# A change to a kernel

A Trainium2 kernel in raw Bass for eight cores. Each change is traced through the code before it is run; then its result is given, and at the end why.

## The inputs

From the reference program:

~~~python
kernel_name = 'mk_decoder_preln_d2_seqx_r8_5d44d4'
~~~

The reference program's inputs, by name, type and shape, before any split over the cores:

~~~text
x: float32 [128, 64, 128]
ctx_1024: float32 [128, 64, 128]
L0_attn_Wq: float32 [128, 128]
L0_attn_Wk: float32 [128, 128]
L0_attn_Wv: float32 [128, 128]
L0_attn_Wo: float32 [128, 128]
L0_xattn_igate_w: float32 [8, 384]
L0_xattn_igate_b: float32 [8]
L0_xattn_fgate_w: float32 [8, 384]
L0_xattn_fgate_b: float32 [8]
L0_xattn_ln_scale: float32 [128]
L0_ffn_gate_w: float32 [8, 128]
L0_ffn_W1: float32 [8, 192, 128]
L0_ffn_W2: float32 [8, 128, 96]
L0_ffn_Ws1: float32 [384, 128]
L0_ffn_Ws2: float32 [128, 192]
L1_attn_ln_gamma: float32 [128]
L1_attn_ln_beta: float32 [128]
L1_attn_Wq: float32 [128, 128]
L1_attn_bq: float32 [128]
L1_attn_Wk: float32 [128, 128]
L1_attn_bk: float32 [128]
L1_attn_Wv: float32 [128, 128]
L1_attn_bv: float32 [128]
L1_attn_Wo: float32 [128, 128]
L1_attn_bo: float32 [128]
L1_xattn_Wq: float32 [128, 128]
L1_xattn_bq: float32 [128]
L1_xattn_Wk: float32 [128, 128]
L1_xattn_bk: float32 [128]
L1_xattn_Wv: float32 [128, 128]
L1_xattn_bv: float32 [128]
L1_xattn_Wo: float32 [128, 128]
L1_xattn_bo: float32 [128]
L1_ffn_wg1: float32 [128, 32]
L1_ffn_bg1: float32 [32]
L1_ffn_wg2: float32 [32, 40]
L1_ffn_bg2: float32 [40]
L1_ffn_We: float32 [20, 128, 128]
L1_ffn_be: float32 [20, 128]
~~~

## The kernel

This version passes the check below. Parts that the changes do not touch are left out, as marked.

~~~python
import concourse.bass as bass
from concourse import mybir
from contextlib import ExitStack
fp32 = mybir.dt.float32
bf16 = mybir.dt.bfloat16
ALU = mybir.AluOpType
ACT = mybir.ActivationFunctionType
AX = mybir.AxisListType
CORES = 8
P = 128
SEQ = 64
BPT = P // SEQ
D = 128
LN_EPS = 1e-5
TG = 2
NB = TG * BPT
TOK = TG * P
def only(n, count):
    return (n,) if 0 <= n < count else ()
class Stage:
    pass
class Bank:
    def __init__(self, ap):
        self.ap, self.left = ap, None
    def claim(self, pe):
        if self.left:
            pe.wait_ge(*self.left)
class Idle:
    def __init__(self, g):
        self.zeros, self.set = g.sb("idle_zeros", [P, P], bf16), g.sem("idle_set")
    def setup_pool(self, pool):
        pool.memset(self.zeros[:, :], 0.0).then_inc(self.set, 1)
    def work(self, pe, bank, count):
        bank.claim(pe)
        for _ in range(count):
            pe.matmul(bank.ap, self.zeros[:, :], self.zeros[:, :].unsqueeze(1).to_broadcast([P, 4, P]), start=True, stop=True)
class Tables:
    EXP_LN, SILU, GELU = "natural_log_exp_and_others", "silu_and_others", "gelu_and_others"
    def __init__(self):
        self.now = None
    def use(self, act, name):
        if self.now != name:
            act.preload_act_table_set(name)
        self.now = name
class LayerNorm:
    def __init__(self, g, name, tiles, by_pool=(), twice=False):
        self.eps, self.tables, self.by_pool, self.twice = g.ln_eps, g.tables, by_pool, twice
        self.roots_of = 2 if twice else 1
        if by_pool:
            self.v, self.halves = (g.sb(f"{name}_{k}", [P, self.roots_of, TG]) for k in ("shifted", "halves"))
            self.halves_set = g.sem(name + "_halves_set")
        self.st = g.sb(name + "_st", [P, tiles, 6])
        self.mv = g.sb(name + "_mv", [P, tiles, 2])
        self.log = g.sb(name + "_log", [P, self.roots_of, tiles])
        self.rstd = g.sb(name + "_rstd", [P, self.roots_of, tiles])
        self.step, self.root_step = g.sem(name + "_step"), g.sem(name + "_root_step")
        self.seen = self.rooted = 0
    def setup_pool(self, pool):
        if self.by_pool:
            pool.memset(self.halves[:, :, :], -0.5).then_inc(self.halves_set, 1)
    def statistics(self, dve, tiles):
        for n, rows in tiles:
            dve.bn_stats(self.st[:, n, :], rows).then_inc(self.step, 1)
        for k, (n, rows) in enumerate(tiles):
            dve.wait_ge(self.step, 2 * TG * self.seen + k + 1)
            dve.bn_aggr(self.mv[:, n, :], self.st[:, n, :]).then_inc(self.step, 1)
        self.seen += 1
    def roots(self, act, first):
        q = slice(first, first + TG)
        while self.rooted in self.by_pool:
            self.rooted += 1
        self.tables.use(act, Tables.EXP_LN)
        act.wait_ge(self.step, 2 * TG * (self.rooted + 1))
        act.activation(self.log[:, 0, q], self.mv[:, q, 1], ACT.Ln, bias=self.eps[:, 0:1]).then_inc(self.root_step, 1)
        if self.twice:
            act.activation(self.log[:, 1, q], self.mv[:, q, 1], ACT.Ln, bias=self.eps[:, 1:2], scale=1.0 + LN_EPS).then_inc(self.root_step, 1)
        act.wait_ge(self.root_step, self.steps_before(self.rooted) + self.roots_of)
        act.activation(self.rstd[:, :, q], self.log[:, :, q], ACT.Exp, scale=-0.5).then_inc(self.root_step, 1)
        self.rooted += 1
    def powers(self, pool, first, call):
        q = slice(first, first + TG)
        v = self.v
        step = self.steps_before(call)
        pool.wait_ge(self.step, 2 * TG * (call + 1))
        pool.tensor_scalar(v[:, 0, :], self.mv[:, q, 1], LN_EPS, None, ALU.add).then_inc(self.root_step, 1)
        if self.twice:
            pool.tensor_scalar(v[:, 1, :], self.mv[:, q, 1], 1.0 + LN_EPS, LN_EPS * LN_EPS, ALU.mult, ALU.add).then_inc(self.root_step, 1)
        pool.wait_ge(self.halves_set, 1)
        pool.wait_ge(self.root_step, step + self.roots_of)
        pool.tensor_tensor(self.rstd[:, :, q], v[:, :, :], self.halves[:, :, :], ALU.pow).then_inc(self.root_step, 1)
    def steps_before(self, call):
        return (self.roots_of + 1) * call
    def wait_roots(self, dve, j):
        dve.wait_ge(self.root_step, self.steps_before(j + 1))
    def mean(self, n):
        return self.mv[:, n, 0:1]
    def scale(self, n):
        return self.rstd[:, 0, n:n + 1]
def group_rows(g, j):
    return [(n, g.x[:, n, :]) for n in range(TG * j, TG * j + TG)]
def linear_attention(g):
    HD = 8
    NH = D // HD
    KVW = D + NH
    EVERY = 2
    NORM, PROJECT, ROPE, SUMS, OUT, WEIGH, FINAL, ADD = 1, 2, 3, 4, 5, 6, 7, 8
    N = g.tiles // TG
    BY_DVE = 2
# ... lines 109 to 120 left out
    at = g.sb("la_at", [P, TG, D])
    atT = g.sb("la_atT", [D, TOK])
    qkv_b, kv_b, o_b, y_b = g.main[0:TG], g.main[2:2 + TG], g.main[4], g.main[5]
    xnT_b, qT_b = g.front
# ... lines 125 to 134 left out
    s.x_ready = lambda j: (x_new, j + 1)
    s.added = lambda j: EVERY * j + ADD
    def group(t, lag):
        return only((t - lag) // EVERY, N) if (t - lag) % EVERY == 0 else ()
    def setup_pool(pool):
        pool.memset(vo[:, :, :, :], 0.0).then_inc(ones_set, 1)
        pool.wait_ge(ones_set, 1)
        for b in range(BPT):
            pool.memset(vo[SEQ * b:SEQ * b + SEQ, :, b, D:KVW], 1.0).then_inc(ones_set, 1)
        pool.wait_ge(ones_set, 1 + BPT)
    def normalise(engine, t, groups):
        for j in group(t, NORM):
            if j in groups:
                ln.wait_roots(engine, j)
                if j >= 1:
                    engine.wait_ge(xnT_ready, j)
                for k in range(TG):
                    engine.tensor_scalar(xn[:, k, :], g.x[:, TG * j + k, :], ln.mean(TG * j + k), ln.scale(TG * j + k),
                                         ALU.subtract, ALU.mult).then_inc(xn_done, 1)
    def pe(pe, t):
        for j in group(t, PROJECT):
            pe.wait_ge(xnT_done, j + 1)
            for k in range(TG):
                qkv_b[k].claim(pe)
                mm = pe.matmul(qkv_ps[:, k, :], xnT[:, P * k:P * k + P], wqkv[:, :], start=True, stop=True)
                qkv_b[k].left = (v_done, BPT * (j + 1))
            mm.then_inc(qkv_done, 1)
        for j in group(t, SUMS):
            pe.wait_ge(qk_done, j + 1)
            qT_b.claim(pe)
            for k in range(TG):
                mm = pe.transpose(qT_ps[:, P * k:P * k + P], qk[:, k, 0:D], g.ident[:, :])
            mm.then_inc(qT_ready, 1)
            qT_b.left = (qT_done, j + 1)
            pe.wait_ge(v_done, BPT * (j + 1))
            if j == 0:
                pe.wait_ge(ones_set, 1 + BPT)
            for k in range(TG):
                kv_b[k].claim(pe)
                mm = pe.matmul(kv_ps[:, k, :, :], qk[:, k, D:2 * D], vo[:, k, :, :], start=True, stop=True)
                kv_b[k].left = (kvm_done, j + 1)
            mm.then_inc(kv_sum, 1)
        for j in group(t, FINAL):
            pe.wait_ge(atT_done, j + 1)
            if j == 0:
                pe.wait_ge(g.early, 16 * g.EARLY)
            y_b.claim(pe)
            for k in range(TG):
                mm = pe.matmul(y_ps[:, D * k:D * k + D], atT[:, P * k:P * k + P], wo[:, :], start=True, stop=True)
            mm.then_inc(y_done, 1)
            y_b.left = (x_new, j + 1)
        for j in group(t, NORM):
            pe.wait_ge(xn_done, TG * j + TG)
            xnT_b.claim(pe)
            for k in range(TG):
                mm = pe.transpose(xnT_ps[:, P * k:P * k + P], xn[:, k, :], g.ident[:, :])
            mm.then_inc(xnT_ready, 1)
            xnT_b.left = (xnT_done, j + 1)
        for j in group(t, OUT):
            pe.wait_ge(qT_done, j + 1)
            pe.wait_ge(kvm_done, j + 1)
            o_b.claim(pe)
            for k in range(TG):
                for h in range(BPT):
                    r = slice(SEQ * h, SEQ * h + SEQ)
                    mm = pe.matmul(o_ps[r, k, :], qT[:, P * k + SEQ * h:P * k + SEQ * h + SEQ], kvm[:, k, h, :], start=True, stop=True)
            mm.then_inc(o_done, 1)
            o_b.left = (at_done, j + 1)
        for j in group(t, WEIGH):
            pe.wait_ge(at_done, j + 1)
            y_b.claim(pe)
            for k in range(TG):
                mm = pe.transpose(y_ps[:, P * k:P * k + P], at[:, k, :], g.ident[:, :])
            mm.then_inc(atT_ready, 1)
            y_b.left = (atT_done, j + 1)
    def act(act, t):
        for j in group(t, FINAL):
# ... lines 212 to 234 left out
        for j in group(t, ROPE):
            act.wait_ge(ones_set, 1 + BPT)
            act.wait_ge(rope_ab, 2 * j + 2)
            if j >= 1:
# ... lines 239 to 242 left out
    def pool(pool, t):
        normalise(pool, t, range(BY_DVE, N))
        for j in group(t, ROPE):
            pool.wait_ge(rope_ab, 2 * j + 2)
            av = ra[:, :, :].rearrange("p t (n two) -> p (t n) two", two=2)
            bv = rb[:, :, :].rearrange("p t (n two) -> p (t n) two", two=2)
            pool.tensor_tensor(av, av, bv[:, :, ::-1], ALU.add).then_inc(rope_sum, 1)
# ... lines 250 to 286 left out
def mlstm(g, x_ready):
    N, ROWS = g.tiles // TG, g.tiles * BPT
    NH, HD = 8, 16
    HP = NH // 2
    VW = HD + 1
    BANKS = 4
    IDLE = 2
    STEPS = dict(stats=9, roots=8, k_turn=8, norm=7, k_copy=7, q_turn=6, q_copy=5, gates=4, masks=4, logs=3, scans=2, args=1,
                 floor_turn=1, floor_exp=0, values=0)
    FIRST_STEPS = {**STEPS, **dict(stats=6, roots=6, k_turn=7, norm=5, k_copy=6, q_turn=5, q_copy=4)}
    SECOND_STEPS = {**STEPS, **dict(stats=8)}
    EXP, WEIGH, VALUES = 1, 2, 3
    LAST = NB + VALUES
# ... lines 300 to 320 left out
    row_b, out_b = g.main[0:BANKS], g.main[4:6]
    f0, f1 = g.front
# ... lines 323 to 333 left out
    VB_SET = 1 + 4
    s.x_ready = lambda j: (x_new, j + 1)
    s.prep = FIRST_STEPS["stats"]
    by_row = lambda m: m.rearrange("p (b t) -> p b t", b=NB)
    def prepared(t, step):
        steps = lambda j: FIRST_STEPS if j == 0 else SECOND_STEPS if j == 1 else STEPS
        return [j for j in range(N) if t == NB * j - steps(j)[step]]
    def setup_pool(pool):
        ln_h.setup_pool(pool)
        pool.memset(vB[:, :, :, :, :, :], 0.0).then_inc(vB_set, 1)
        pool.wait_ge(vB_set, 1)
        for u in range(2):
            for h2 in range(2):
                pool.memset(vB[SEQ * h2:SEQ * h2 + SEQ, u, :, :, h2, HD:VW], 1.0).then_inc(vB_set, 1)
        pool.wait_ge(vB_set, VB_SET)
# ... lines 349 to 435 left out
            ln.roots(act, TG * j)
        for j in only((t - LAST - 1) // NB, N - 1) if (t - LAST - 1) % NB == 0 else ():
            ln_h.roots(act, 0)
    def pe(pe, t):
        for r in only(t, ROWS):
            j, u, b, bank = r // NB, r // NB % 2, r % NB, row_b[r % BANKS]
            if b == 0:
                pe.wait_ge(qG_done, HP * j + HP)
                pe.wait_ge(kE_done, 2 * j + 2)
                pe.wait_ge(argL_done, 2 * j + 2)
                pe.wait_ge(argR_done, HP * j + HP)
            g.idle.work(pe, bank, IDLE)
            pe.matmul(s_ps[r % BANKS], kE[:, u, b, :, :], qG[:, u, :, SEQ * b:SEQ * b + SEQ], start=True, stop=True)
            pe.matmul(e_ps[r % BANKS], argL[:, u, b, :, :], argR[:, u, b, :, :], start=True, stop=False)
            pe.matmul(e_ps[r % BANKS], g.ident16[:, :], causal[:, :].unsqueeze(1).to_broadcast([P, HP, SEQ]),
                      start=False, stop=True).then_inc(scores_ready, 1)
            bank.left = (c_done, r + 1)
        for r in only(t - VALUES, ROWS):
            j, u, b, n = r // NB, r // NB % 2, r % NB, r // BPT
            q = slice(SEQ * (r % BPT), SEQ * (r % BPT) + SEQ)
            pe.wait_ge(c_done, r + 1)
            if b == 0:
                pe.wait_ge(vB_done, 2 * j + 2)
            if r % BPT == 0:
                out_b[n % 2].claim(pe)
            for hp in range(HP):
                mm = pe.matmul(out_ps[n % 2][q, 2 * VW * hp:2 * VW * hp + 2 * VW], cT[:, r % BANKS, hp, :],
                               vB[:, u, b, hp, :, :], start=True, stop=True)
            mm.then_inc(pv_done, 1)
            out_b[n % 2].left = (h_done, 2 * j + 2)
        for j in prepared(t, "floor_turn"):
            pe.wait_ge(gate_step, j * 6 + 6)
            f0.claim(pe)
            for k in range(TG):
                mm = pe.transpose(fl_ps[:, k, :], floor[:, P * k:P * k + P], g.ident[0:NH, 0:NH])
            mm.then_inc(fl_ready, 1)
            f0.left = (fl_done, j + 1)
        for j in prepared(t, "gates"):
            if j == 0:
                pe.wait_ge(casts_done, 2)
                pe.wait_ge(g.mid, 16)
            pe.wait_ge(qT_done, j + 1)
            pe.wait_ge(kT_done, j + 1)
            f0.claim(pe)
            pe.matmul(gate_ps[0:40, :], wg[:, 0, :], qT[:, :], start=True, stop=False)
            pe.matmul(gate_ps[0:40, :], wgc[:, :], kT[:, :], start=False, stop=True).then_inc(gates_ready, 1)
            f0.left = (gate_step, j * 6 + 4)
        for j in prepared(t, "q_turn"):
            pe.wait_ge(q_done, TG * j + TG)
            f1.claim(pe)
            for k in range(TG):
                mm = pe.transpose(qT_ps[:, P * k:P * k + P], q_tok[:, k, :], g.ident[:, :])
            mm.then_inc(qT_in_ps, 1)
            f1.left = (qT_done, j + 1)
        for j in prepared(t, "k_turn"):
            if j == 0:
                pe.wait_ge(g.ctx_in, 16 * g.CTX_LOADS)
            f1.claim(pe)
            for k in range(NB):
                mm = pe.transpose(kT_ps[:, SEQ * k:SEQ * k + SEQ], g.ctx_rows[0:SEQ, NB * j + k, :], g.ident[0:SEQ, 0:SEQ])
            mm.then_inc(kT_in_ps, 1)
            f1.left = (kT_done, j + 1)
# ... lines 498 to 513 left out
    def dve(dve, t):
# ... lines 515 to 534 left out
        for j in prepared(t, "stats"):
            dve.wait_ge(*x_ready(j))
            ln.statistics(dve, group_rows(g, j))
            if j == 0:
# ... lines 539 to 566 left out
            if j >= 1:
                dve.wait_ge(fl_ready, j)
            dve.wait_ge(gate_step, j * 6 + 5)
            dve.tensor_tensor(floor[:, :], cs[:, :], cm[:, :], ALU.add).then_inc(gate_step, 1)
    s.pe, s.act, s.pool, s.dve, s.setup_pool = pe, act, pool, dve, setup_pool
    return s
def router(g, name, hidden, x_ready):
    if hidden:
        ROOTS, NORM, TURN, COPY, HIDDEN, GELU, LOGITS, BEST, EXP, SECOND, WEIGHTS = 0, 1, 1, 2, 2, 3, 3, 4, 4, 5, 6
    else:
        ROOTS, NORM, TURN, COPY, LOGITS, BEST, EXP, SECOND, WEIGHTS = 1, 2, 3, 4, 5, 6, 7, 7, 8
    N, EVERY = g.tiles // TG, 4
    BG = 1
    BT, BTOK = BG * TG, BG * TOK
    POOL_NORMS = 0 if hidden else N
    E = 20 if hidden else 8
    F = 32
    s = Stage()
    ln = LayerNorm(g, name + "_ln", g.tiles, by_pool=() if hidden else [N - 1])
    wgate, first = g.c[name + "_gate"], g.c[name + "_first"]
    if hidden:
# ... lines 588 to 599 left out
    f0, f1 = g.front
    tr_ps = f0.ap[:, 0:TOK]
    h_b, lg_b = (f0, f0) if hidden else (None, f1)
# ... lines 603 to 611 left out
    def group(t, lag):
        return only((t - lag) // EVERY, N) if (t - lag) % EVERY == 0 else ()
    def block(t, lag):
        return [j // BG for j in group(t, lag) if j % BG == BG - 1]
    def normalise(engine, t, groups):
        for j in group(t, NORM):
            if j in groups:
                ln.wait_roots(engine, j)
                if j >= 1:
                    engine.wait_ge(tr_ready, j)
                for k in range(TG):
                    n = TG * j + k
                    engine.tensor_scalar(xn[:, k, :], g.x[:, n, :], ln.mean(n), ln.scale(n),
                                         ALU.subtract, ALU.mult).then_inc(xn_done, 1)
    def pe(pe, t):
        for j in group(t, TURN):
            pe.wait_ge(xn_done, TG * j + TG)
            f0.claim(pe)
            for k in range(TG):
                mm = pe.transpose(tr_ps[:, P * k:P * k + P], xn[:, k, :], g.ident[:, :])
            mm.then_inc(tr_ready, 1)
            f0.left = (xT_done, j + 1)
        if hidden:
            for b in block(t, HIDDEN):
                if b == 0:
                    pe.wait_ge(g.last, 16)
                pe.wait_ge(*s.xT_ready(BG * b + BG - 1))
                h_b.claim(pe)
                pe.matmul(h_b.ap[0:F, 0:BTOK], wg1, xT[:, BTOK * b:BTOK * b + BTOK], start=True, stop=True).then_inc(h_ready, 1)
                h_b.left = (h_done, b + 1)
        for b in block(t, LOGITS):
            if hidden:
                pe.wait_ge(h_done, b + 1)
            else:
                if b == 0:
                    pe.wait_ge(g.mid, 16)
                pe.wait_ge(*s.xT_ready(BG * b + BG - 1))
            lg_b.claim(pe)
            for k in range(BT):
                mm = pe.matmul(lg_ps[:, k, :], hT[:, P * k:P * k + P] if hidden else xT[:, BTOK * b + P * k:BTOK * b + P * k + P],
                               wgate, start=True, stop=True)
            mm.then_inc(lg_ready, 1)
            lg_b.left = (lg_done, b + 1)
    def act_first(act, t):
        for j in group(t, COPY):
            act.wait_ge(tr_ready, j + 1)
            act.activation(xT[:, TOK * j:TOK * j + TOK], tr_ps, ACT.Copy).then_inc(xT_done, 1)
# ... lines 659 to 673 left out
    def pool(pool, t):
        normalise(pool, t, range(POOL_NORMS))
        for j in group(t, ROOTS):
            if j in ln.by_pool:
                ln.powers(pool, TG * j, j)
    def then(dve, op):
        steps[0] += 1
        op.then_inc(top_step, 1)
        dve.wait_ge(top_step, steps[0])
    def dve_first(dve, t):
        for b in block(t, WEIGHTS):
            dve.wait_ge(ex_done, b + 1)
            then(dve, dve.tensor_reduce(den[:, :], ex[:, :, :], AX.X, ALU.add))
            then(dve, dve.reciprocal(den[:, :], den[:, :]))
            then(dve, dve.tensor_tensor(pick[:, 0, :, :], pick[:, 0, :, :], ex[:, :, :], ALU.mult))
            dve.tensor_tensor(rw[:, BT * b:BT * b + BT, 0:E], pick[:, 0, :, :], over_experts(den[:, :]),
                              ALU.mult).then_inc(rw_done, 1)
            dve.wait_ge(rw_done, b + 1)
    def dve(dve, t):
        def best(k, src):
            then(dve, dve.tensor_tensor(eq[:, :, :], src[:, :, :], over_experts(top[:, k, :]), ALU.is_equal))
            then(dve, dve.tensor_tensor_scan(flat(pre[:, :, :]), flat(first), flat(eq[:, :, :]), 0.0, ALU.mult, ALU.add))
            then(dve, dve.scalar_tensor_tensor(out=pick[:, k, :, :], in0=pre[:, :, :], scalar=1.0, in1=eq[:, :, :],
                                          op0=ALU.is_equal, op1=ALU.mult))
        normalise(dve, t, range(POOL_NORMS, N))
        for j in group(t, 0):
            dve.wait_ge(*x_ready(j))
            ln.statistics(dve, group_rows(g, j))
        for b in block(t, BEST):
# ... lines 703 to 720 left out
def silu_experts(g, router, x_ready):
    N, E, UNITS = g.tiles // TG, 8, 8
    SILU, HIDDEN, WEIGHT, WEIGH, DOWN, HB = 1, 2, 3, 4, 5, 4
    OUT = UNITS + DOWN
    PARTS = [slice(32 * k, 32 * k + E + 1) for k in range(3)]
    PARTS_END = PARTS[2].stop
    CASTS = (-24, -22, -20)
    UP = 3
# ... lines 729 to 738 left out
    up_b, b_b, out_b = g.main[0:UP], g.main[3:5], g.main[5]
    f0 = g.front[0]
# ... lines 741 to 747 left out
    s.x_ready = lambda j: (x_new, j + 1)
    ALL = N * UNITS
    def setup_pool(pool):
        pool.memset(rw[:, :, :], 0.0).then_inc(cleared, 1)
        pool.memset(sel[:, :, :], 0.0).then_inc(cleared, 1)
        pool.wait_ge(cleared, 2)
        pool.memset(rw9[:, :, E:E + 1], 1.0).then_inc(cleared, 1)
        pool.wait_ge(cleared, 3)
    def group(t, lag):
        return only((t - lag) // UNITS, N) if (t - lag) % UNITS == 0 else ()
# ... lines 758 to 782 left out
    def pe(pe, t):
        for n in only(t, ALL):
            k, unit = n // UNITS, n % UNITS
            bank = up_b[n % UP]
            if n == 0:
                pe.wait_ge(g.late, 16)
            if unit == 0:
                pe.wait_ge(*router.xT_ready(k))
            bank.claim(pe)
            for half in range(2):
                mm = pe.matmul(bank.ap[:, TOK * half:TOK * half + TOK], w1[:, half, unit, :], xT[:, TOK * k:TOK * k + TOK],
                               start=True, stop=True)
            mm.then_inc(up_ready, 1)
            bank.left = (hid_done, n + 1)
        for k in group(t, 0):
            pe.wait_ge(*router.rw_ready(k))
            if k == 0:
                pe.wait_ge(cleared, 3)
            f0.claim(pe)
            for q in range(TG):
                mm = pe.transpose(rw_ps[:, P * q:P * q + P], rw9[:, TG * k + q, :], g.ident[:, :])
            mm.then_inc(rwT_ready, 1)
            f0.left = (rw_part, k * 4 + 2)
        for n in only(t - WEIGHT, ALL):
            k, unit = n // UNITS, n % UNITS
            bank = b_b[n % 2]
            if n == 0:
                pe.wait_ge(casts_done, 3)
            if unit == 0:
                pe.wait_ge(rw_part, k * 4 + 4)
            bank.claim(pe)
            pe.matmul(bank.ap[:, 0:TOK], sel[:, unit, :], rw[:, k % 2, :], start=True, stop=True).then_inc(b_ready, 1)
            bank.left = (hw_done, n + 1)
        for n in only(t - DOWN, ALL):
            k, unit = n // UNITS, n % UNITS
            pe.wait_ge(hw_done, n + 1)
            if unit == 0:
                out_b.claim(pe)
            mm = pe.matmul(out_ps, w2[:, unit, :], hw[:, n % 2, :], start=(unit == 0), stop=(unit == UNITS - 1))
            mm.then_inc(part_done, 1)
            if unit == UNITS - 1:
                out_b.left = (yT_done, k + 1)
        for k in group(t, OUT):
            pe.wait_ge(yT_done, k + 1)
            turn_b(k).claim(pe)
            for q in range(TG):
                mm = pe.transpose(turn_b(k).ap[:, P * q:P * q + P], yT[:, P * q:P * q + P], g.ident[:, :])
            mm.then_inc(y_ready, 1)
            turn_b(k).left = (x_new, k + 1)
# ... lines 832 to 855 left out
def softmax_attentions(g, x_ready):
    G, M, HD = 4, 4, 8
    H, W = G * M, M * SEQ
    HB, VW = H // 2, HD + 1
    OWN = g.tiles // TG
    GROUPS, PAIRS, PPG = 2 * OWN, 2 * g.tiles, TG
    GH = G // 2
    HALF = GH * W
    PREP, PAUSE = 8, 3
    MAX, EXP, TURN, VALUES = 1, 2, 3, 5
    WEIGH, FINAL, ADD = 9, 10, 11
    SCALE = 1.0 / HD ** 0.5
# ... lines 868 to 874 left out
    W_ = {n: {k: g.c[f"{n}_{k}"] for k in ("wqk", "wv", "wo", "bo", "cols")} for n in ("sa", "xa")}
# ... lines 876 to 888 left out
    VBS = 3
# ... lines 890 to 894 left out
    at = g.sb("at_at", [P, TG, D])
    atT = g.sb("at_atT", [D, TOK])
    s_b, pT_b, at_b = g.main[0:4], g.main[4], g.main[5]
    f0, f1 = g.front
# ... lines 899 to 910 left out
    SET = 3
    s.x_ready = lambda j: (x_new, OWN + j + 1)
    before = lambda j: x_ready(j) if causal(j) else (x_new, j - OWN + 1)
    by_row = lambda m: m.rearrange("p (b s) -> p b s", b=NB)
    local = lambda j: j % OWN
    def halves(t, lag):
        return (half_at[t - lag],) if t - lag in half_at else ()
    def group(t, lag):
        return (starts.index(t - lag),) if t - lag in starts else ()
    own = lambda t, lag: [j for j in group(t, lag) if causal(j)]
    other = lambda t, lag: [j for j in group(t, lag) if not causal(j)]
    def measured(t):
        return [j for j in group(t, -PREP) if j not in ln.by_pool] + [j for j in group(t, -PREP - 1) if j in ln.by_pool]
    def q_k_done(j):
        return (rope_done, 2 * j + 2) if causal(j) else (qk_out, 2 * j + 2)
    def setup_pool(pool):
        ln.setup_pool(pool)
        pool.memset(vB[:, :, :, :, :], 0.0).then_inc(setup_done, 1)
        pool.wait_ge(setup_done, 1)
        for half in range(2):
            ones = vB[SEQ * half:SEQ * half + SEQ, :, :, :, VW * half + HD:VW * half + VW]
            pool.memset(ones, 1.0).then_inc(setup_done, 1)
        pool.wait_ge(setup_done, SET)
# ... lines 934 to 968 left out
    def act(act, t):
# ... lines 970 to 987 left out
        for k, half in halves(t, TURN):
            act.wait_ge(pT_ready, 2 * k + half + 1)
            if k >= 2:
                act.wait_ge(pv_done, 2 * (k - 2) + half + 1)
            act.activation(pT[:, k % 2, half, :], pT_b.ap, ACT.Copy).then_inc(pT_done, 1)
        for j in group(t, -5):
            act.wait_ge(aT_ready, j + 1)
            if j >= 1:
                act.wait_ge(v_ready, j)
            if causal(j):
                cols = W_["sa"]["cols"]
                act.activation(acT[:, 0, :], f0.ap[:, 0:TOK], ACT.Identity, bias=cols[:, 6:7], scale=cols[:, 5:6]).then_inc(aT_done, 1)
            else:
                act.activation(acT[:, :, :], f0.ap.rearrange("p (k n) -> p k n", k=2), ACT.Copy).then_inc(aT_done, 1)
        for j in own(t, -1) + other(t, -2):
            act.wait_ge(*q_k_done(j))
# ... lines 1004 to 1013 left out
    def pe(pe, t):
        if t == -PREP - 1:
            pe.wait_ge(casts_done, 3)
            f1.claim(pe)
            for k, n in enumerate(("sa", "xa")):
                mm = pe.matmul(f1.ap[:, D * k:D * k + D], bvb[:, k, :], W_[n]["wo"], start=True, stop=True)
            mm.then_inc(bias_ready, 1)
            f1.left = (ybias_done, 2)
        for k, half in halves(t, TURN):
            pe.wait_ge(exp_done, 2 * k + half + 1)
            pT_b.claim(pe)
            for c in range(4):
                gr, pr = GH * half + c // 2, c % 2
                mm = pe.transpose(pT_b.ap[:, P * c:P * c + P], prob[:, k % 2, gr, P * pr:P * pr + P], g.ident[:, :])
            mm.then_inc(pT_ready, 1)
            pT_b.left = (pT_done, 2 * k + half + 1)
        for k, half in halves(t, 0):
            j = k // PPG
            u = j % 2
            if k % PPG == 0 and half == 0:
                pe.wait_ge(km_done, j + 1)
                pe.wait_ge(mask_done, M // 2 * (j + 1))
            for gr in range(GH * half, GH * half + GH):
                s_b[gr].claim(pe)
                if causal(j):
                    pe.matmul(s_b[gr].ap[:, 0:W], g.ident16[:, :], cm[:, :].unsqueeze(1).to_broadcast([P, M, SEQ]),
                              start=True, stop=False, skip_group_check=True)
            for gr in range(GH * half, GH * half + GH):
                f = slice(M * HD * gr, M * HD * gr + M * HD)
                for i in range(BPT):
                    b = k % PPG * BPT + i
                    mm = pe.matmul(s_b[gr].ap[SEQ * i:SEQ * i + SEQ, 0:W], ra[f, u, 0, SEQ * b:SEQ * b + SEQ], km[f, u, b, :, :],
                                   start=not causal(j), stop=True, tile_position=(M * HD * gr, SEQ * i), skip_group_check=True)
            mm.then_inc(s_ready, 1)
            for gr in range(GH * half, GH * half + GH):
                s_b[gr].left = (sub_done, 2 * k + half + 1)
        for j in group(t, -6):
            pe.wait_ge(an_done, TG * j + TG)
            f0.claim(pe)
            for k in range(TG):
                mm = pe.transpose(f0.ap[:, P * k:P * k + P], an[:, k, :], g.ident[:, :])
            if not causal(j):
                if j == OWN:
                    pe.wait_ge(g.tokens_in, 16)
                for k in range(TG):
                    mm = pe.transpose(f0.ap[:, TOK + P * k:TOK + P * k + P], g.ctx_tokens[:, TG * local(j) + k, :], g.ident[:, :])
            mm.then_inc(aT_ready, 1)
            f0.left = (aT_done, j + 1)
        for j in own(t, -1) + other(t, -4):
            bank = f1 if causal(j) else f0
            pe.wait_ge(aT_done, j + 1)
            bank.claim(pe)
# ... lines 1066 to 1070 left out
        for j in group(t, -4):
# ... lines 1072 to 1074 left out
            pe.matmul(f1.ap[:, 0:TOK], wqk[n][:, 0, :], acT[:, 0, :], start=True, stop=True)
            pe.matmul(f1.ap[:, TOK:2 * TOK], wqk[n][:, 1, :], acT[:, 0 if causal(j) else 1, :], start=True, stop=True).then_inc(qk_ready, 1)
            f1.left = (qk_out, 2 * j + 2)
            if causal(j):
# ... lines 1079 to 1083 left out
        for k, half in halves(t, VALUES):
# ... lines 1085 to 1089 left out
            for c in range(HB // 2):
                n = HB // 2 * half + c
                for i in range(BPT):
                    q = slice(SEQ * i, SEQ * i + SEQ)
                    mm = pe.matmul(o_ps[q, k % PPG, 2 * VW * n:2 * VW * n + 2 * VW], pT[:, k % 2, half, P * c + SEQ * i:P * c + SEQ * i + SEQ],
                                   vB[:, j % VBS, k % PPG * BPT + i, n, :], start=True, stop=True, tile_position=(0, SEQ * i))
            mm.then_inc(pv_done, 1)
            at_b.left = (at_done, j + 1)
        for j in group(t, WEIGH):
            pe.wait_ge(at_done, j + 1)
            f1.claim(pe)
            for k in range(TG):
                mm = pe.transpose(y_ps[:, P * k:P * k + P], at[:, k, :], g.ident[:, :])
            mm.then_inc(at_turned, 1)
            f1.left = (atT_done, j + 1)
        for j in group(t, FINAL):
            pe.wait_ge(atT_done, j + 1)
            f1.claim(pe)
            for k in range(TG):
                mm = pe.matmul(y_ps[:, D * k:D * k + D], atT[:, P * k:P * k + P], W_[name(j)]["wo"], start=True, stop=True)
            mm.then_inc(y_ready, 1)
            f1.left = (x_new, j + 1)
    def rotate(dve, j, part):
        bank, dst, ready, done = ((f1, ra[:, j % 2], qk_ready, qk_out), (f0, rb, qk2_ready, rb_done))[part]
        dve.wait_ge(ready, j + 1)
        if part == 0 and j >= 2:
            dve.wait_ge(s_ready, 2 * PPG * (j - 1))
        if part == 1 and j >= 1:
            dve.wait_ge(rope_done, 2 * j)
        for k in range(2):
            c = 2 * part + k
            dve.scalar_tensor_tensor(out=by_row(dst[:, k, :]), in0=by_row(bank.ap[:, TOK * k:TOK * k + TOK]),
                                     scalar=W_["sa"]["cols"][:, c:c + 1], in1=rope[:, part, :].unsqueeze(1).to_broadcast([D, NB, SEQ]),
                                     op0=ALU.add, op1=ALU.mult).then_inc(done, 1)
    def dve(dve, t):
# ... lines 1125 to 1129 left out
        if t == -PREP:
            dve.wait_ge(bias_ready, 1)
            for k, n in enumerate(("sa", "xa")):
                dve.tensor_tensor(ybias[:, k, :], f1.ap[:, D * k:D * k + D], W_[n]["bo"], ALU.add).then_inc(ybias_done, 1)
        for j in group(t, ADD):
            rows = g.x[:, TG * local(j):TG * local(j) + TG, :]
# ... lines 1136 to 1183 left out
def linear_experts(g, router, out_tokens):
    E, C = 20, 4
    CH = E // C
    BY_ACT, BY_DVE = (1, 3), (0, 2, 4)
    N = g.tiles
    EARLY = 3
    PAIR, BIAS, FOLD, ADD = 3, 5, 5, 6
    HURRIED, LAST = N - 2, N - 1
# ... lines 1192 to 1202 left out
    def tile(t, lag=0):
        return only((t - lag) // 2, N) if (t - lag) % 2 == 0 else ()
    def group(t, lag):
        return only((t - lag) // (2 * TG), N // TG) if (t - lag) % (2 * TG) == 0 else ()
    def products(t):
        return [(n, c) for n in tile(t) for c in range(EARLY)] + [(n, c) for n in tile(t, 1) for c in range(EARLY, CH)]
    def sync(sp):
        for j in range(N // TG):
            sp.wait_ge(x_new, TG * j + TG)
            sp.dma_start(out_tokens[:, TG * j:TG * j + TG, :], g.x[:, TG * j:TG * j + TG, :]).then_inc(g.stored, 16)
        sp.wait_ge(g.stored, 16 * (N // TG))
    def act(act, t):
# ... lines 1215 to 1217 left out
        for n, c in products(t - 1):
            if c in BY_ACT:
                if n % TG == 0:
                    act.wait_ge(*router.rw_ready(n // TG))
                act.wait_ge(e_ready, n * CH + c + 1)
                if c == BY_ACT[0] and n >= 2:
# ... lines 1224 to 1228 left out
    def pe(pe, t):
        for n, c in products(t):
            bank = e_b(n, c)
            if n == 0:
                pe.wait_ge(g.last, 16)
            if n % TG == 0 and c == 0:
                pe.wait_ge(*router.xT_ready(n // TG))
            bank.claim(pe)
            pe.matmul(bank.ap, xT[:, P * n:P * n + P], we[:, c, :], start=True, stop=True).then_inc(e_ready, 1)
            bank.left = (act_prod, n * 2 + BY_ACT.index(c) + 1) if c in BY_ACT else (dve_prod, n * 3 + BY_DVE.index(c) + 1)
        for j in group(t, 2):
            pe.wait_ge(*router.rw_ready(j))
            rwT_b.claim(pe)
            for q in range(TG):
                mm = pe.transpose(rwT_b.ap[0:E, P * q:P * q + P], rw[:, TG * j + q, :], g.ident[:, :])
            mm.then_inc(rwT_ready, 1)
            rwT_b.left = (rwT_done, j + 1)
        for n in tile(t, BIAS):
            pe.wait_ge(rwT_done, n // TG + 1)
            b_b.claim(pe)
            pe.matmul(b_b.ap[:, 0:D], rwT[:, n // TG, P * (n % TG):P * (n % TG) + P], be, start=True, stop=True).then_inc(b_ready, 1)
            b_b.left = (part_done, n + 1)
    def pool(pool, t):
        for n in tile(t, PAIR):
# ... lines 1253 to 1268 left out
            for c, ready, count in ((3, act_prod, n * 2 + 2), (4, dve_prod, n * 3 + 3)):
                pool.wait_ge(acc_done, n * 4 + c - 1)
                pool.wait_ge(ready, count)
                pool.tensor_tensor(sum_, sum_, p[:, c, :], ALU.add).then_inc(acc_done, 1)
    def dve(dve, t):
# ... lines 1274 to 1282 left out
        for n, c in products(t - 1):
            if c in BY_DVE:
                if n % TG == 0:
                    dve.wait_ge(*router.rw_ready(n // TG))
                if c == BY_DVE[0] and n >= 2:
                    dve.wait_ge(acc_done, (n - 1) * 4)
# ... lines 1289 to 1316 left out
PACKS = {
# ... lines 1318 to 1326 left out
    at = 0
# ... lines 1328 to 1339 left out
def decoder_kernel(nc, w, shapes, x_tokens, ctx_tokens, ctx_rows, out_tokens, tiles):
    g = Stage()
    with ExitStack() as held:
        g.tiles = tiles
        g.sb = lambda name, shape, dt=fp32: held.enter_context(nc.sbuf_tensor(name, shape, dt))
        g.sem = lambda name: held.enter_context(nc.semaphore(name))
# ... lines 1346 to 1349 left out
        g.rw = {"r0": g.sb("r0_rw", [P, tiles, 9])}
        g.xT = {"r0": g.sb("r0_xT", [D, tiles * P])}
# ... lines 1352 to 1357 left out
        psum = held.enter_context(nc.psum_tensor("psum", [P, 8, 512], fp32))
        banks = [Bank(psum[:, k, :]) for k in range(8)]
        g.main_all, g.main, g.front = psum, banks[0:6], banks[6:8]
        g.x_in = [g.sem(f"x_in{j}") for j in range(tiles // TG)]
        g.first, g.early, g.mid, g.late, g.last = (g.sem(n + "_in") for n in PACKS)
# ... lines 1363 to 1365 left out
        g.args_in, g.ARG_LOADS = g.sem("args_in"), 2
        g.stored = g.sem("stored")
        ident16_done = g.sem("ident16_done")
        g.tables = Tables()
        g.idle = Idle(g)
        g.ln_eps, g.eps_set = g.sb("ln_eps", [P, 2]), g.sem("eps_set")
        r0 = router(g, "r0", False, lambda j: ml.x_ready(j))
        se = silu_experts(g, r0, lambda j: ml.x_ready(j))
        at = softmax_attentions(g, se.x_ready)
        whole = g.sb
        with ExitStack() as shared:
            g.sb = lambda name, shape, dt=fp32: shared.enter_context(nc.sbuf_tensor(name, shape, dt))
            g.argL = g.sb("ml_argL", [40, 2, NB, 2, SEQ])
            g.argR = g.sb("ml_argR", [40, 2, NB, 4, SEQ])
            la = linear_attention(g)
            ml = mlstm(g, la.x_ready)
        g.sb = whole
        g.rw["r1"] = g.sb("r1_rw", [P, tiles, 20])
        g.xT["r1"] = g.sb("r1_xT", [D, tiles * P])
        r1 = router(g, "r1", True, at.x_ready)
        le = linear_experts(g, r1, out_tokens)
        start, at_tick = {}, 0
        start[la] = 0
        start[ml] = start[la] + la.added(0) + ml.prep
        start[r0] = start[ml] + 9
        start[se] = start[ml] + 18
        start[at] = start[se] + 34
        start[r1] = start[at] + at.added(0)
        start[le] = start[at] + at.ticks
        order = [la, ml, r0, se, at, r1, le]
        late_order = [la, ml, r0, se, at, le, r1]
        ticks = range(-1, start[le] + 2 * tiles + 6)
        with nc.Block() as blk:
            @blk.sync
            def _(sp):
                for j in range(tiles // TG):
                    sp.dma_start(g.x[:, TG * j:TG * j + TG, :], x_tokens[:, TG * j:TG * j + TG, :]).then_inc(g.x_in[j], 16)
                sp.dma_start(packs["mid"][:, :], w["mid"]).then_inc(g.mid, 16)
                sp.dma_start(g.ctx_rows[:, :, :], ctx_rows).then_inc(g.ctx_in, 16)
                sp.dma_start(g.argL[:, :, :, :, :], w["argL"]).then_inc(g.args_in, 16)
                sp.dma_start(g.argR[:, :, :, :, :], w["argR"]).then_inc(g.args_in, 16)
                sp.dma_start(packs["late"][:, :], w["late"]).then_inc(g.late, 16)
                sp.dma_start(g.ctx_tokens[:, :, :], ctx_tokens).then_inc(g.tokens_in, 16)
                sp.dma_start(packs["last"][:, :], w["last"]).then_inc(g.last, 16)
                le.sync(sp)
            @blk.scalar
            def _(act):
                act.dma_start(packs["first"][:, :], w["first"]).then_inc(g.first, 16)
                act.dma_start(packs["early"][:, :], w["early"]).then_inc(g.early, 16)
                for t in ticks:
                    r1.act_first(act, t - start[r1])
                    for s in late_order:
                        if s is r0:
                            s.act_first(act, t - start[s])
                        s.act(act, t - start[s])
            @blk.tensor
            def _(pe):
                pe.wait_ge(g.idle.set, 1)
                pe.wait_ge(g.first, 16)
                pe.wait_ge(ident16_done, 1)
                for t in ticks:
                    for s in late_order:
                        s.pe(pe, t - start[s])
            @blk.gpsimd
            def _(pool):
                g.idle.setup_pool(pool)
                pool.memset(g.ln_eps[:, 0:1], LN_EPS).then_inc(g.eps_set, 1)
                pool.memset(g.ln_eps[:, 1:2], LN_EPS * LN_EPS).then_inc(g.eps_set, 1)
                for s in (la, ml, r0, se, at):
                    s.setup_pool(pool)
                for t in ticks:
                    for s in order:
                        s.pool(pool, t - start[s])
            @blk.vector
            def _(dve):
                dve.wait_ge(g.first, 16)
                dve.tensor_copy(g.ident16[:, :], g.ident).then_inc(ident16_done, 1)
                for t in ticks:
                    for s in late_order:
                        if s is le:
                            r1.dve_first(dve, t - start[r1])
                        s.dve(dve, t - start[s])
                        if s is r0:
                            s.dve_first(dve, t - start[s])
def shape_constants():
# ... lines 1451 to 1458 left out
    c["rope_c"] = np.tile(np.repeat(cos, 2, axis=1), (2, 32))
    s = np.stack([sin, -sin], axis=-1).reshape(64, 8)
    c["rope_s"] = np.tile(s, (2, 32))
# ... lines 1462 to 1468 left out
    c["ml_keep"] = np.tile(1.0 - first, (8, 1))
    c["ml_restart"] = np.tile(-1e30 * first, (8, 1))
# ... lines 1471 to 1473 left out
    c["ml_causal"] = np.tile(np.where(t <= s, 0.0, -1e30), (2, 1))
# ... lines 1475 to 1482 left out
    c["at_rope"] = np.stack([np.tile(np.repeat(cos.T, 2, axis=0), (16, 1)),
                             np.tile(np.stack([-sin.T, sin.T], axis=1).reshape(8, 64), (16, 1))], axis=1)
    c["at_causal"] = np.tile(np.where(s <= t, 0.0, -1e30), (2, 1))
    return {k: np.ascontiguousarray(v, dtype=np.float32) for k, v in c.items()}
def laid_out(inputs):
# ... lines 1488 to 1501 left out
    c["ml_scale"] = np.tile(i["L0_xattn_ln_scale"], (128, 1))
# ... lines 1503 to 1515 left out
    for name, src, extra in (("sa", "L1_attn", True), ("xa", "L1_xattn", False)):
# ... lines 1517 to 1521 left out
        c[name + "_bo"] = np.tile(i[src + "_bo"], (128, 1))
# ... lines 1523 to 1531 left out
    c["r1_bg2"] = np.tile(i["L1_ffn_bg2"][0:20], (128, 1))
    return {k: np.ascontiguousarray(v) for k, v in c.items()}
def packed(arrays, keys):
    import numpy as np
    flat = [arrays[k].reshape(arrays[k].shape[0], -1) for k in keys]
    return np.concatenate([np.pad(a, ((0, 128 - a.shape[0]), (0, 0))) for a in flat], axis=1)
def kernel(**inputs):
# ... lines 1539 to 1548 left out
    rows_twice = lambda m: _np.ascontiguousarray(_np.tile(m.transpose(1, 0, 2), (BPT, 1, 1)))
# ... lines 1550 to 1553 left out
    aps = {k: nc.dram_tensor(f"in_{k}", v.shape, _mybir.dt.from_np(v.dtype), kind="ExternalInput").ap()
           for k, v in per_core[0].items()}
    out = nc.dram_tensor("out", per_core[0]["x"].shape, _mybir.dt.float32, kind="ExternalOutput").ap()
# ... lines 1557 to 1561 left out
~~~

## The check

Each version is built for the chip and then run in the instruction-level simulator with its race detector on. The run must end, and the outputs must be finite and agree with the reference within bounds. A version can fail by a data race, a semaphore race, a deadlock, NaN or inf, wrong values, a read of memory that it has not written, or a refusal by the build. The simulator fills memory that was never written with NaN and refuses most reads of bytes that still belong to an earlier tile. The race detector takes semaphore waits and drains, with what follows from them, as order. Queue order serves between TensorE's matmuls and transposes, except in the row-tile case below; on another engine it does not order a compute instruction's write after an earlier compute instruction's read, whatever the distance. It also counts as data races, when nothing orders them, two engines on one PSUM bank and 32-partition quadrant, reads included; two matmuls from different row tiles of one tiling mode into one bank and quadrant; and two Pool instructions in which different Q7 cores both read or both write the same 16 partitions, the cores being counted from each operand's start partition. A wait on an engine's compute instruction covers its earlier compute instructions. Most reads of SBUF or PSUM bytes last written under another tensor's name are refused, padding included.

## Change 1, to the kernel above

~~~diff
--- before.py
+++ after.py
@@ -15,6 +15,7 @@
 TG = 2
 NB = TG * BPT
 TOK = TG * P
+WARM_START = 16
 def only(n, count):
     return (n,) if 0 <= n < count else ()
 class Stage:
@@ -31,7 +32,8 @@
     def setup_pool(self, pool):
         pool.memset(self.zeros[:, :], 0.0).then_inc(self.set, 1)
     def work(self, pe, bank, count):
-        bank.claim(pe)
+        if count:
+            bank.claim(pe)
         for _ in range(count):
             pe.matmul(bank.ap, self.zeros[:, :], self.zeros[:, :].unsqueeze(1).to_broadcast([P, 4, P]), start=True, stop=True)
 class Tables:
@@ -153,6 +155,8 @@
                                          ALU.subtract, ALU.mult).then_inc(xn_done, 1)
     def pe(pe, t):
         for j in group(t, PROJECT):
+            if j == 1:
+                g.idle.work(pe, qkv_b[0], 6)
             pe.wait_ge(xnT_done, j + 1)
             for k in range(TG):
                 qkv_b[k].claim(pe)
@@ -160,6 +164,7 @@
                 qkv_b[k].left = (v_done, BPT * (j + 1))
             mm.then_inc(qkv_done, 1)
         for j in group(t, SUMS):
+            g.idle.work(pe, qT_b, 4 if j == N - 1 else 0)
             pe.wait_ge(qk_done, j + 1)
             qT_b.claim(pe)
             for k in range(TG):
@@ -175,6 +180,7 @@
                 kv_b[k].left = (kvm_done, j + 1)
             mm.then_inc(kv_sum, 1)
         for j in group(t, FINAL):
+            g.idle.work(pe, y_b, 2)
             pe.wait_ge(atT_done, j + 1)
             if j == 0:
                 pe.wait_ge(g.early, 16 * g.EARLY)
@@ -191,6 +197,7 @@
             mm.then_inc(xnT_ready, 1)
             xnT_b.left = (xnT_done, j + 1)
         for j in group(t, OUT):
+            g.idle.work(pe, o_b, 2)
             pe.wait_ge(qT_done, j + 1)
             pe.wait_ge(kvm_done, j + 1)
             o_b.claim(pe)
@@ -201,6 +208,7 @@
             mm.then_inc(o_done, 1)
             o_b.left = (at_done, j + 1)
         for j in group(t, WEIGH):
+            g.idle.work(pe, y_b, 4 if j == N - 1 else 0)
             pe.wait_ge(at_done, j + 1)
             y_b.claim(pe)
             for k in range(TG):
@@ -439,6 +447,8 @@
     def pe(pe, t):
         for r in only(t, ROWS):
             j, u, b, bank = r // NB, r // NB % 2, r % NB, row_b[r % BANKS]
+            if r == 0:
+                g.idle.work(pe, bank, 8)
             if b == 0:
                 pe.wait_ge(qG_done, HP * j + HP)
                 pe.wait_ge(kE_done, 2 * j + 2)
@@ -453,6 +463,8 @@
         for r in only(t - VALUES, ROWS):
             j, u, b, n = r // NB, r // NB % 2, r % NB, r // BPT
             q = slice(SEQ * (r % BPT), SEQ * (r % BPT) + SEQ)
+            if r % BPT == 0:
+                g.idle.work(pe, out_b[n % 2], 3 if r >= ROWS - BPT else 0)
             pe.wait_ge(c_done, r + 1)
             if b == 0:
                 pe.wait_ge(vB_done, 2 * j + 2)
@@ -464,6 +476,7 @@
             mm.then_inc(pv_done, 1)
             out_b[n % 2].left = (h_done, 2 * j + 2)
         for j in prepared(t, "floor_turn"):
+            g.idle.work(pe, f0, 6 if j == 0 else 0)
             pe.wait_ge(gate_step, j * 6 + 6)
             f0.claim(pe)
             for k in range(TG):
@@ -570,7 +583,7 @@
             dve.tensor_tensor(floor[:, :], cs[:, :], cm[:, :], ALU.add).then_inc(gate_step, 1)
     s.pe, s.act, s.pool, s.dve, s.setup_pool = pe, act, pool, dve, setup_pool
     return s
-def router(g, name, hidden, x_ready):
+def router(g, name, hidden, x_ready, warm):
     if hidden:
         ROOTS, NORM, TURN, COPY, HIDDEN, GELU, LOGITS, BEST, EXP, SECOND, WEIGHTS = 0, 1, 1, 2, 2, 3, 3, 4, 4, 5, 6
     else:
@@ -625,6 +638,7 @@
                                          ALU.subtract, ALU.mult).then_inc(xn_done, 1)
     def pe(pe, t):
         for j in group(t, TURN):
+            g.idle.work(pe, f0, warm[j])
             pe.wait_ge(xn_done, TG * j + TG)
             f0.claim(pe)
             for k in range(TG):
@@ -643,6 +657,7 @@
             if hidden:
                 pe.wait_ge(h_done, b + 1)
             else:
+                g.idle.work(pe, lg_b, 4 if b >= 2 else 0)
                 if b == 0:
                     pe.wait_ge(g.mid, 16)
                 pe.wait_ge(*s.xT_ready(BG * b + BG - 1))
@@ -809,6 +824,7 @@
             if n == 0:
                 pe.wait_ge(casts_done, 3)
             if unit == 0:
+                g.idle.work(pe, bank, 5 if k == N - 1 else 0)
                 pe.wait_ge(rw_part, k * 4 + 4)
             bank.claim(pe)
             pe.matmul(bank.ap[:, 0:TOK], sel[:, unit, :], rw[:, k % 2, :], start=True, stop=True).then_inc(b_ready, 1)
@@ -1020,6 +1036,7 @@
             mm.then_inc(bias_ready, 1)
             f1.left = (ybias_done, 2)
         for k, half in halves(t, TURN):
+            g.idle.work(pe, pT_b, 1)
             pe.wait_ge(exp_done, 2 * k + half + 1)
             pT_b.claim(pe)
             for c in range(4):
@@ -1031,6 +1048,7 @@
             j = k // PPG
             u = j % 2
             if k % PPG == 0 and half == 0:
+                g.idle.work(pe, s_b[0], 3 if j < 3 else 0)
                 pe.wait_ge(km_done, j + 1)
                 pe.wait_ge(mask_done, M // 2 * (j + 1))
             for gr in range(GH * half, GH * half + GH):
@@ -1048,6 +1066,7 @@
             for gr in range(GH * half, GH * half + GH):
                 s_b[gr].left = (sub_done, 2 * k + half + 1)
         for j in group(t, -6):
+            g.idle.work(pe, f0, 4 if j < 3 else 0)
             pe.wait_ge(an_done, TG * j + TG)
             f0.claim(pe)
             for k in range(TG):
@@ -1096,6 +1115,7 @@
             mm.then_inc(pv_done, 1)
             at_b.left = (at_done, j + 1)
         for j in group(t, WEIGH):
+            g.idle.work(pe, f1, 5 if j == GROUPS - 1 else 0)
             pe.wait_ge(at_done, j + 1)
             f1.claim(pe)
             for k in range(TG):
@@ -1232,6 +1252,7 @@
             if n == 0:
                 pe.wait_ge(g.last, 16)
             if n % TG == 0 and c == 0:
+                g.idle.work(pe, bank, 8 if n == N - TG else 0)
                 pe.wait_ge(*router.xT_ready(n // TG))
             bank.claim(pe)
             pe.matmul(bank.ap, xT[:, P * n:P * n + P], we[:, c, :], start=True, stop=True).then_inc(e_ready, 1)
@@ -1369,7 +1390,7 @@
         g.tables = Tables()
         g.idle = Idle(g)
         g.ln_eps, g.eps_set = g.sb("ln_eps", [P, 2]), g.sem("eps_set")
-        r0 = router(g, "r0", False, lambda j: ml.x_ready(j))
+        r0 = router(g, "r0", False, lambda j: ml.x_ready(j), warm=(0, 0, 4, 4))
         se = silu_experts(g, r0, lambda j: ml.x_ready(j))
         at = softmax_attentions(g, se.x_ready)
         whole = g.sb
@@ -1382,7 +1403,7 @@
         g.sb = whole
         g.rw["r1"] = g.sb("r1_rw", [P, tiles, 20])
         g.xT["r1"] = g.sb("r1_xT", [D, tiles * P])
-        r1 = router(g, "r1", True, at.x_ready)
+        r1 = router(g, "r1", True, at.x_ready, warm=(0, 2, 2, 9))
         le = linear_experts(g, r1, out_tokens)
         start, at_tick = {}, 0
         start[la] = 0
@@ -1421,6 +1442,7 @@
             @blk.tensor
             def _(pe):
                 pe.wait_ge(g.idle.set, 1)
+                g.idle.work(pe, g.front[1], WARM_START)
                 pe.wait_ge(g.first, 16)
                 pe.wait_ge(ident16_done, 1)
                 for t in ticks:
~~~

### Trace

1. The hunks, in order.
 - `WARM_START = 16`. `Idle.work` now claims only when `count` is nonzero.
 - linear_attention: idle matmuls on `qkv_b[0]` (bank 0, j==1), `qT_b` (bank 7, last j), `y_b` (bank 5, every FINAL), `o_b` (bank 4, every OUT), `y_b` (WEIGH, last j).
 - mlstm: bank 0 at r==0, `out_b[n % 2]` for the last two rows, `f0` (bank 6) at floor_turn j==0.
 - router: `f0` with `warm[j]`, and `lg_b` (bank 7) for b>=2, on the non-hidden router.
 - silu_experts: `b_b[n % 2]` at the last group.
 - softmax_attentions: `pT_b` (bank 4) at every TURN, `s_b[0]` (bank 0) for j<3, `f0` at lag -6 for j<3, `f1` (bank 7) at WEIGH of the last j.
 - linear_experts: `e_b(6,0)`.
 - decoder: the `warm` tuples, and 16 idles on `g.front[1]` at the start.

2. `Idle.work`. With count 0 it emits nothing, so the many `... else 0` calls are empty. Existing `g.idle.work(pe, bank, IDLE)` passes 2 and still claims. Each idle is a K=128, M=128 matmul of 4*128 = 512 fp32 columns, exactly one bank. `zeros` is memset by Pool and PE first does `pe.wait_ge(g.idle.set, 1)`. Operands are legal and written.

3. Start: `g.idle.work(pe, g.front[1], WARM_START)` follows the `idle.set` wait. `left` is None, so there is no wait. No engine has read bank 7 yet, and its later writers are PE instructions of the same queue. No race.

4. Could moving a claim ahead of another wait deadlock? In every hunk the same Bank object is claimed again a few lines later, with no PE instruction but the idles between. For `s_b[0]` the guard is `half == 0`, whose loop begins at gr=0, the same bank. For `e_b(6,0)`, `bank.claim(pe)` follows. PE would wait for the same set of semaphore values before moving on, so no new cycle arises.

5. The real question at each place is whether `left` alone covers every reader, because the idle write now comes before waits that used to precede any write. `warm` has four entries, so N=4, tiles=8. The groups are indexed 0 to 3, so `warm[j]` stays in range.

6. PROJECT j=1, tick 4. `qkv_b[0].left = (v_done, 2)` from j=0. Bank 0 is also read by the rope products. ACT at ROPE has `act.wait_ge(rope_ab, 2 * j + 2)`, after which it fills the values; the copies themselves are left out. `v_done` after that wait carries the rope reads with it, which closes it as far as printed.

7. SUMS j=3, la tick 10. start[ml] = 0+8+6 = 14. mlstm uses bank 7 at k_turn j=0 (tick 7) and q_turn j=0 (tick 9), so `left` is ml's `(qT_done, 1)`. k_turn j=1 is also tick 10, but `la` comes before `ml` in `late_order`. The old code wrote this bank under the same claim, and `qk_done` concerns la's own SBUF data.

8. FINAL j, tick 2j+7. `y_b.left = (atT_done, j+1)` from WEIGH at 2j+6, which is the same value the next wait names. WEIGH j=3, tick 12: `left = (x_new, 3)`, set at tick 11. The residual add reads y and raises `x_new`. ml's first use of bank 5 comes after tick 17. Nothing live is overwritten.

9. OUT j, tick 2j+5. `o_b.left = (at_done, j)`. WEIGH reads the complete `at` after `at_done`, so every read of `o_ps` that builds `at` precedes that value. Idles come before the first `o_ps` matmul, so no partial result is erased.

10. mlstm r=0, tick 14. Bank 0's last user is PROJECT j=3 at tick 8, `left = (v_done, 8)`, covered as in step 6. VALUES: ROWS=16, so idles occur at r=14 only (r % 2 == 0), n=7, `out_b[1]`. Its previous user is n=5 (rows 10 and 11, j=2), `left = (h_done, 6)`. Could r=15 erase r=14's half? `if r % BPT == 0` excludes it. silu_experts begins at tick 32, after this tick 31.

11. floor_turn j=0, ml tick -1, absolute 13. `f0.left = (gate_step, 4)` was set at gates, absolute 10; la's last NORM use of bank 6 is tick 7. Formerly `pe.wait_ge(gate_step, 6)` stood before the write, so coverage by 4 alone is newly relied on. Does an instruction raising step 5 or 6 read `gate_ps`? Step 6 is printed: `dve.tensor_tensor(floor[:, :], cs[:, :], cm[:, :], ...)`, operands without a bank. Step 5 and its operands are in left-out lines. The code itself declares 4 as the release of this bank, and floor waits for 5 before reading `cm`, which fits step 5 being a running maximum over SBUF data. No fault is shown, and a small risk remains.

12. Router r0 starts at 23; TURN j=2 and 3 are ticks 34 and 38. At tick 32 silu_experts put its transposes in `f0`, `left = (rw_part, 2)`. The old TURN had only the unrelated `xn_done` wait beside that claim. At 38 `left = (xT_done, 3)`, the ACT copy. LOGITS b=2 and 3: `left = (lg_done, b)`; the wait that formerly preceded the claim is on the xT copy, not on logits readers. Left-out BEST lines hold those readers.

13. Router r1: `f0` carries TURN, hidden and logits results; each sets `left` (`xT_done`, `h_done`, `lg_done`), and attention's uses set `aT_done` and the like. One Bank object is shared, so the claim always names PE's latest use.

14. silu_experts WEIGHT n=24: bank `b_b[0]` (3), `left = (hw_done, 23)` from n=22. The bank's product is consumed to make `hw`. This closes.

15. Attention starts at 32+34 = 66. TURN comes no earlier than 69. Bank 4's last expert use is n=31 at tick 66, `left = (hw_done, 32)`. Afterwards `pT_done`, raised by ACT's whole-bank copy, releases it. `s_b[0]`: for j=0 `left` is the experts' `hid_done`; for j=1, k=2, it is `(sub_done, 3)`, the subtraction after the max. j<3 are all causal, so a full-array `ident16` matmul with start=True comes next, then the row tiles as before; no idle comes from a row tile of the same tiling mode.

16. Lag -6, j=1: `f0.left` was set in left-out lines; `rotate` part 1 raises `rb_done` twice per group, the natural release. WEIGH j=7 on `f1` is preceded by linear_experts' transposes of the router weights, released by `rwT_done`. Again the same claim stood directly before the transposes.

17. linear_experts n=6, c=0: `left` is the `act_prod` or `dve_prod` of that bank's previous product, its reader. `e_b` is left out, but the matmul already writes the full `bank.ap`.

18. Values: every idle comes before the real write, and the first real matmul or transpose into each region uses start=True or is a transpose. For `s_b[0]` the causal matmul clears the bits. Zeros therefore add nothing, and stale `has_written` bits do not matter; the Trainium skill's PSUM page says first_mm clears the bank's bits over the quadrants it writes, then overwrites. Only PE increments on real results signal readers, so semaphore counts are unchanged.

19. Weighing: no printed line gives a race, a cycle or an erased result. The riskiest new access is the idle write to `f0` at floor_turn j=0; it is closed by `f0.left = (gate_step, j * 6 + 4)` together with the printed step 6, subject to the hidden step 5. The forecast is a pass.

Verdict before the run: it passes the check (chance of passing: 88 in 100).

### Result

The version passed the check. It also gave the right result on a Trainium2 chip.

## Why change 1 passed

A near version failed with a data race:

~~~text
PsumBankConflict: PSUM bank conflict (core 0): DVE READ(psum) and the earlier PE WRITE(psum) both use PSUM bank 4, partitions 0-31, and nothing orders them: the earlier instruction is PE instruction #218 and engine DVE is only synchronized with PE instructions through #207.
Prior Instruction I-1311 :  PE Matmult out=[dt.float32@psum_set+2150:[[4096, 64], [1, 34]]] in=[dt.float32@ml_vB_set+646:[[1088, 128], [1, 34]], dt.float32@ml_cT_set+192:[[1024, 128], [1, 64]]] start_tensor_calc=True stop_tensor_calc=True tile_size=(128, 64) tile_position=(0, 0)  update:S[ml_pv_done]++1
[cut]
~~~

From that version to this one:

~~~diff
--- before.py
+++ after.py
@@ -469,4 +469,6 @@
             if b == 0:
                 pe.wait_ge(vB_done, 2 * j + 2)
+            if r % BPT == 0:
+                out_b[n % 2].claim(pe)
             for hp in range(HP):
                 mm = pe.matmul(out_ps[n % 2][q, 2 * VW * hp:2 * VW * hp + 2 * VW], cT[:, r % BANKS, hp, :],
@@ -1037,4 +1039,5 @@
             g.idle.work(pe, pT_b, 1)
             pe.wait_ge(exp_done, 2 * k + half + 1)
+            pT_b.claim(pe)
             for c in range(4):
                 gr, pr = GH * half + c // 2, c % 2
@@ -1066,4 +1069,5 @@
             g.idle.work(pe, f0, 4 if j < 3 else 0)
             pe.wait_ge(an_done, TG * j + TG)
+            f0.claim(pe)
             for k in range(TG):
                 mm = pe.transpose(f0.ap[:, P * k:P * k + P], an[:, k, :], g.ident[:, :])
~~~

It holds because every conditional idle call leaves the bank's own `claim` in place. `if count:` makes `g.idle.work(pe, bank, 0)` skip `bank.claim(pe)` as well as the matmuls. In mlstm's values step the count is 0 until `r >= ROWS - BPT`, that is for every pair of rows except 14 and 15. For rows 4, 8 and 12 among them, only `out_b[n % 2].claim(pe)` makes PE wait for `h_done`, DVE's release of the bank. The first use of each `out_b` bank waits instead for what linear_attention left there.

The near version lacks that line. The named matmul writes psum offset 2150 = 4*512 + 102, so bank 4 and hp=3. Its vB offset 646 = 544 + 102 gives u=1, b=0, so r is 4 or 12 and n is 2 or 6, both `out_b[0]`. The DVE read is likely that of the bank's previous contents, n=0 or n=4. For r=4 the skipped wait is `h_done` at 2, for r=12 it is 6. DVE's order reaches PE only through #207 and the write is #218, so the pair is unordered.

The deciding rule comes from the message and the PSUM page alike: two engines on one bank and quadrant must be ordered, reads included. The page reports collisions on trn2; the near version on a chip is not run.

The trace in hindsight. The forecast was right. One statement is too wide: step 4 says that in every hunk the same Bank object is claimed again a few lines later, but the start hunk's `g.front[1]` is not. That does no harm, since its `left` is None, as step 3 found. For the other hunks step 4 is right and decided the forecast, but it used this only against deadlock. Step 2 saw that count 0 emits nothing, but no step joined the two to say that the later claim is the sole guard on some zero-count trips, such as r=4. Steps 6, 11, 12, 15, 16 and 17 rested partly on left-out lines for the bank's readers or for `e_b`. The pass shows no conflict there in the simulator, including step 11's doubt about `gate_step` 4 against 6 at `f0`.

To carry over. When a helper that also takes a bank's release wait is made to do nothing for count 0, check on every trip with count 0 that the bank is still claimed before the first real matmul or transpose into it.
